# A change to a kernel

A Trainium2 kernel in raw Bass. Each change is traced through the code before it is run; then its result is given, and at the end why.

## The inputs

From the reference program:

~~~python
kernel_name = 'mk_gnn_resnorm_d1_gnn_r8_98109c'
_drawn_inputs = setup_inputs
def setup_inputs(seed: int=0):
    np.random.seed(seed)
    _w = jnp.asarray
    def _rec_inputs():
        import jax
        import jax.numpy as jnp
        _gk = jax.random.key(seed)
        x = -8.776e-05 + 1 * jax.random.normal(jax.random.fold_in(_gk, 1), (12500, 128), jnp.float32)
        src = jax.random.randint(jax.random.fold_in(_gk, 2), (400000,), 0, 12500, jnp.int32)
        dst = jnp.minimum((12500 * jax.random.uniform(jax.random.fold_in(_gk, 3), (400000,)) ** 2.0).astype(jnp.int32), 99999)
        _o = jnp.argsort(dst, stable=True)
        src = src[_o]
        dst = dst[_o]
        edge_weight = jax.random.uniform(jax.random.fold_in(_gk, 12), (400000,), jnp.float32, 0.0, 12)
        return (x, src, dst, edge_weight)
    x, src, dst, edge_weight = _rec_inputs()
    def _L0_gnn_setup():
        import jax, jax.numpy as jnp
        import numpy as np
        import math
        N_ATOMS = 5000
        HIDDEN = 128
        NUM_RBF = 50
        CUTOFF = 10.0
        N_EDGES = 80000
        key = jax.random.key(seed)
        ks = jax.random.split(key, 12)
        s = lambda fan_in: 1.0 / np.sqrt(fan_in)
        inp = {'h': jax.random.normal(ks[0], (N_ATOMS, HIDDEN), dtype=jnp.float32), 'edge_index': jax.random.randint(ks[1], (2, N_EDGES), 0, N_ATOMS, dtype=jnp.int64), 'distances': jax.random.uniform(ks[2], (N_EDGES,), dtype=jnp.float32) * 12.0, 'fw1': jax.random.uniform(ks[3], (NUM_RBF, HIDDEN), jnp.float32, -s(NUM_RBF), s(NUM_RBF)), 'fb1': jnp.zeros((HIDDEN,), jnp.float32), 'fw2': jax.random.uniform(ks[4], (HIDDEN, HIDDEN), jnp.float32, -s(HIDDEN), s(HIDDEN)), 'fb2': jnp.zeros((HIDDEN,), jnp.float32), 'pw': jax.random.uniform(ks[5], (HIDDEN, HIDDEN), jnp.float32, -s(HIDDEN), s(HIDDEN)), 'pb': jnp.zeros((HIDDEN,), jnp.float32), 'mw1': jax.random.uniform(ks[6], (HIDDEN, HIDDEN), jnp.float32, -s(HIDDEN), s(HIDDEN)), 'mb1': jnp.zeros((HIDDEN,), jnp.float32), 'mw2': jax.random.uniform(ks[7], (HIDDEN, HIDDEN), jnp.float32, -s(HIDDEN), s(HIDDEN)), 'mb2': jnp.zeros((HIDDEN,), jnp.float32)}
        return inp
    _L0_gnn_all = _L0_gnn_setup()
    _L0_gnn_in = {k: v for k, v in _L0_gnn_all.items() if k in ('fw1', 'fb1', 'fw2', 'fb2', 'pw', 'pb', 'mw1', 'mb1', 'mw2', 'mb2')}
    del _L0_gnn_all
    return {'x': x, 'src': src, 'dst': dst, 'edge_weight': edge_weight, 'L0_gnn_fw1': _L0_gnn_in['fw1'], 'L0_gnn_fb1': _L0_gnn_in['fb1'], 'L0_gnn_fw2': _L0_gnn_in['fw2'], 'L0_gnn_fb2': _L0_gnn_in['fb2'], 'L0_gnn_pw': _L0_gnn_in['pw'], 'L0_gnn_pb': _L0_gnn_in['pb'], 'L0_gnn_mw1': _L0_gnn_in['mw1'], 'L0_gnn_mb1': _L0_gnn_in['mb1'], 'L0_gnn_mw2': _L0_gnn_in['mw2'], 'L0_gnn_mb2': _L0_gnn_in['mb2']}
def setup_inputs(seed=0):
    import zlib
    import numpy as np
    out = dict(_drawn_inputs(seed))
    spreads = {'L0_gnn_fb1': (0.0, 0.8),
     'L0_gnn_fb2': (0.0, 0.346),
     'L0_gnn_pb': (0.0, 0.432),
     'L0_gnn_mb1': (0.0, 0.512),
     'L0_gnn_mb2': (0.0, 0.1)}
    factors = {'edge_weight': 4.688, 'L0_gnn_fw1': 8.0, 'L0_gnn_fw2': 7.36, 'L0_gnn_pw': 3.245}
    for name, (base, spread) in spreads.items():
        noise = np.random.default_rng([zlib.crc32(name.encode()), seed]).standard_normal(out[name].shape)
        drawn = base * np.exp(spread * noise) if base else spread * noise
        out[name] = jnp.asarray(drawn.astype(out[name].dtype))
    for name, factor in factors.items():
        out[name] = (out[name] * factor).astype(out[name].dtype)
    return out
~~~

## The kernel

This version passes the check below. Parts that the changes do not touch are left out, as marked.

~~~python
import math
from contextlib import ExitStack
import concourse.bass as bass
from concourse import mybir
F32, I32, I16, BF16 = mybir.dt.float32, mybir.dt.int32, mybir.dt.int16, mybir.dt.bfloat16
ALU, ACT, AX = mybir.AluOpType, mybir.ActivationFunctionType, mybir.AxisListType
NODES, HIDDEN, EDGES = 12500, 128, 400000
RBF, CUTOFF, EPS = 50, 10.0, 1e-5
WIDTH = CUTOFF / RBF * 0.5
P = 128
EDGE_COLS = 625
ROWS = EDGES // EDGE_COLS
ROW_GROUPS = ROWS // P
KEPT = 2 * P
ROW_SLOTS = KEPT + P
STEPS = EDGE_COLS.bit_length()
ID_BITS = NODES.bit_length()
ID_MASK = (1 << ID_BITS) - 1
TABLE_ROWS = NODES
FAR = 2 * CUTOFF
NO_NODE = 65536.0
# ... lines 22 to 27 stand in the diff
ALL_WINDOWS = AGG_COLS // WIDE
TILES = 564
MACROS = TILES // MACRO
GROUP_STARTS = (0, 96, 208, 320, 436, TILES)
GROUPS = len(GROUP_STARTS) - 1
GROUP_SIZES = [GROUP_STARTS[k + 1] - GROUP_STARTS[k] for k in range(GROUPS)]
UNITS = -(-TILES // UNIT)
SLOT_MACROS = 4
GATHERED_TILES = max(SLOT_MACROS * MACRO, 2 * UNIT)
def group_of(m):
    k = max(g for g in range(GROUPS) if GROUP_STARTS[g] <= MACRO * m)
    return k, MACRO * m - GROUP_STARTS[k]
ALL_TILES = EDGES // P
GENERAL_TILES = 125
ALL_GROUPS = ALL_TILES // GENERAL_TILES
ALL_UNITS = P // UNIT
CHUNK = 4
SLICE_NODES = P * CHUNK
SLICES = -(-NODES // SLICE_NODES)
CHUNK_ROWS = 125
CHUNK_NODES = CHUNK_ROWS * CHUNK
CHUNKS = NODES // CHUNK_NODES
NODE_AFTER = (30, 41, 50, 57, 64, 70, 75, 80, 85, 90, 94, 98, 102, 106, 109, 113,
              116, 120, 123, 126, 129, 132, 135, 138, 141)
LAST = CHUNKS - 1
ROOTS = ((0, 4), (4, 8), (8, 12), (12, 16), (16, 20), (20, 22), (22, 24), (24, 25))
BATCH_OF = [next(b for b, (lo, hi) in enumerate(ROOTS) if lo <= i < hi) for i in range(CHUNKS)]
RING = 8
FB2, MB2 = range(2)
N_BIAS = 2
CLEARED = 5
ROOT_MAGIC = 1595932665.0
ROOT_STEPS = ((0.703952253 * 2.38924456, -0.703952253), (1.5, -0.5))
COS = [(-1) ** k / math.factorial(2 * k) for k in range(9)]
N_DROP, N_SHIFT0, N_PAIR = 0, 3, 3 + STEPS
N_SPREAD, N_ENDS, N_FIND, N_ADDRESS = 3, 5, 6, 9
N_SELECT, N_ANGLE, N_COSINE, N_ROWS, N_TABLES = 18, 19, 20, 21, 23
def start_of(k):
    return GROUP_STARTS[k - 1] // MACRO - 3
def slice_rows(i):
    return min(SLICE_NODES, NODES - i * SLICE_NODES) // CHUNK
def is_last(i):
    return i % CHUNKS == LAST
def in_parts(rows):
    return [(0, rows)] if rows % 16 == 0 else [(0, rows // 16 * 16), (rows // 16 * 16, rows)]
def out_parts(i):
    return in_parts(CHUNK_ROWS) if is_last(i) else [(0, CHUNK_ROWS)]
def slice_transfers(i):
    return sum(len(in_parts(slice_rows(j))) for j in range(i % RING, i + 1, RING))
def out_transfers(i):
    return sum(len(out_parts(j)) for j in range(i % RING, i + 1, RING))
# ... lines 79 to 82 left out
def build(nc, x, src, dst, edge_weight, fw1, fb1, fw2, fb2, pw, pb, mw1, mb1, mw2, mb2, out):
    ctx = ExitStack()
    with ctx:
        def sb(name, shape, dtype=F32):
            return ctx.enter_context(nc.sbuf_tensor(name, shape, dtype))
# ... lines 88 to 110 left out
        iota_f = sb("iota_f", [P, WIDE])
# ... lines 112 to 132 left out
        bias_parts = sb("bias_parts", [1, 3, N_BIAS, P], BF16)
        bias_lanes = sb("bias_lanes", [P, N_BIAS, P], BF16)
        bias_rhs = sb("bias_rhs", [P, N_BIAS, CHUNK, P], BF16)
        one_lanes = sb("one_lanes", [P, P], BF16)
        near_dist = sb("near_dist", [P, 2, EDGE_COLS])
        near_ids = sb("near_ids", [P, EDGE_COLS], I32)
        src_in = sb("src_in", [P, EDGE_COLS], I32)
        dst_in = sb("dst_in", [P, EDGE_COLS], I32)
        pairs = sb("pairs", [P, ROW_SLOTS, 2], I32)
        pairs_f = pairs.bitcast(F32)
        drop = sb("drop", [P, EDGE_COLS])
        dropped = sb("dropped", [P, EDGE_COLS])
        move = sb("move", [P, EDGE_COLS], I16)
        moves_now = sb("moves_now", [P, EDGE_COLS], I16)
        ones_cols = sb("ones_cols", [P, EDGE_COLS])
        counts = sb("counts", [P, ROW_GROUPS])
        before = sb("before", [P, ROW_GROUPS + 1])
        spread = sb("spread", [P, P])
        ends = sb("ends", [P, ROWS])
        ended = sb("ended", [P, ROWS])
        row_at = sb("row_at", [P, 1])
        row_at_i = sb("row_at_i", [P, 1], I32)
        quad = sb("quad", [P, 4])
        splits = sb("splits", [P, 4])
        row_start = sb("row_start", [P, 1])
        address = sb("address", [P, 3])
        address_i = sb("address_i", [P, 3], I32)
        left = sb("left", [P, 1])
        held = sb("held", [P, 1])
        worse = sb("worse", [P, 1])
        bad = sb("bad", [P, 1])
        pieces = [sb(f"piece{i}", [P, P, 2], I32) for i in range(3)]
        piece_f = pieces[0].bitcast(F32)
        past_end = sb("past_end", [P, P])
        from_next = [sb(f"from_next{i}", [P, P], I32) for i in range(2)]
        row_dist = sb("row_dist", [P, P])
        row_cut = sb("row_cut", [P, P])
        row_src = sb("row_src", [P, P])
        row_dst = sb("row_dst", [P, P])
        row_int = sb("row_int", [P, 3, P], I32)
        row_a = sb("row_a", [P, P])
        row_b = sb("row_b", [P, P])
        row_min = sb("row_min", [P, 1])
        reach = sb("reach", [P, 1])
        src_tab = [sb(f"src_tab{i}", [P, P], I32) for i in range(2)]
        dst_tab = [sb(f"dst_tab{i}", [P, P]) for i in range(2)]
        cut_tab = [sb(f"cut_tab{i}", [P, P]) for i in range(2)]
        base_tab = [sb(f"base_tab{i}", [1, P], I32) for i in range(2)]
        outside_i = sb("outside_i", [P, 1], I32)
        dist_bc = sb("dist_bc", [P, 2, MACRO, 2 * P])
        square = sb("square", [P, MACRO * 2 * P])
# ... lines 184 to 191 stand in the diff
        x_t = sb("x_t", [P, 2, 512])
        node_act = sb("node_act", [P, CHUNK_NODES])
        stats = sb("stats", [P, CHUNK, 6])
        mean_var = sb("mean_var", [P, RING, CHUNK, 2])
        var_eps = sb("var_eps", [P, RING, CHUNK])
        var_i = var_eps.bitcast(I32)
        root = sb("root", [P, RING, CHUNK])
        root_i = root.bitcast(I32)
        root_sq = sb("root_sq", [P, RING, CHUNK])
        rstd = sb("rstd", [P, RING, CHUNK])
        shift = sb("shift", [P, RING, CHUNK])
        def bank(name):
            return ctx.enter_context(nc.psum_tensor(name, [P, 512], F32))
        ps_h = [bank("ps_h0"), bank("ps_h1")]
        ps_w = [bank("ps_w0"), bank("ps_w1")]
        ps_sum = [bank("ps_sum0"), bank("ps_sum1")]
        ps_rows = bank("ps_rows")
        ps_node = bank("ps_node")
        def node_bank(i):
            return ps_rows if is_last(i) else ps_node
        weights_loaded = sem("weights_loaded")
        biases_loaded = sem("biases_loaded")
        pb_loaded = sem("pb_loaded")
        biases_split = sem("biases_split")
        bias_placed = sem("bias_placed")
        biases_ready = sem("biases_ready")
        pw_loaded = sem("pw_loaded")
        const_built = sem("const_built")
        pool_step = sem("pool_step")
        dve_step = sem("dve_step")
        lanes_ready = sem("lanes_ready")
        banks_marked = sem("banks_marked")
        sums_cleared = sem("sums_cleared")
        dist_cleared = sem("dist_cleared")
        x_loaded = [sem(f"x_loaded{i}") for i in range(RING)]
        x_turned = sem("x_turned")
        x_t_ready = sem("x_t_ready")
        projected = sem("projected")
        proj_copied = sem("proj_copied")
        proj_stored = [sem(f"proj_stored{i}") for i in range(RING)]
        proj_table = sem("proj_table")
        edge_dist_loaded = sem("edge_dist_loaded")
        edge_ids_loaded = sem("edge_ids_loaded")
        edges_used = sem("edges_used")
        compacted = sem("compacted")
        rows_stored = sem("rows_stored")
        no_ends_stored = sem("no_ends_stored")
        row_counted = sem("row_counted")
        ends_spread = sem("ends_spread")
        ends_ready = sem("ends_ready")
# ... lines 242 to 248 left out
        class Pass:
            def __init__(self, name, slots):
# ... lines 251 to 263 left out
                self.msg_ready = sem(name + "_msg_ready")
                self.summed = sem(name + "_summed")
                self.added = sem(name + "_added")
        main = Pass("main", SLOT_MACROS)
        general = Pass("general", MACRO)
# ... lines 269 to 302 left out
        def _(sp):
# ... lines 304 to 394 left out
            for unit in range(UNITS):
# ... lines 396 to 398 left out
                k = group_of(min(MACRO * unit + MACRO, MACROS) - 1)[0]
# ... lines 400 to 402 left out
                load_unit(unit, unit % 2, main.dist_loaded, min(MACRO, MACROS - MACRO * unit))
# ... lines 404 to 406 left out
            for m in range(MACRO * UNITS - 10, MACROS + 4):
# ... lines 408 to 412 left out
            with sp.If(outside > 0):
                sp.wait_ge(main_over, 1)
                with sp.Fori(0, ALL_GROUPS) as k:
                    sp.wait_ge(general.tables_ready, k + 1)
# ... lines 417 to 420 left out
                    sp.wait_ge(general.squared, k * ALL_UNITS + 1)
                    sp.dma_start(tile_dist[0:P, :], row_dist[:, :]).then_inc(general_dist_stored, 16)
                    sp.wait_ge(general_dist_stored, 16 * (k + 1))
                    for q in range(ALL_UNITS):
                        sp.wait_ge(general.squared, k * ALL_UNITS + (q + 1))
                        load_unit(q, 0, general.dist_loaded)
# ... lines 427 to 437 left out
        def _(pool):
# ... lines 439 to 450 left out
            step(nc.gpsimd.tensor_copy(iota_f[:, :], iota_i[:, :]))
# ... lines 452 to 485 left out
            def gather_tile(table, c, slot, done):
                nc.gpsimd.indirect_dma_start(
                    out=gathered[:, slot, :], out_offset=None, in_=proj,
# ... lines 489 to 505 left out
            for m in range(MACROS):
# ... lines 507 to 510 left out
                if m >= SLOT_MACROS:
                    pool.wait_ge(main.msg_ready, m - SLOT_MACROS + 1)
                for t in range(MACRO):
                    gather_tile(src_tab[k % 2], c + t, MACRO * (m % SLOT_MACROS) + t,
                                main.gathered[m % SLOT_MACROS])
            pool.wait_ge(outside_ready, 1)
            outside = pool.value_load(outside_i[0:1, 0:1], min_val=0, max_val=2 * P)
            with pool.If(outside > 0):
                pool.wait_ge(main_over, 1)
                with pool.Fori(0, ALL_GROUPS) as k:
                    pool.wait_ge(general.tables_ready, k + 2)
                    for q in range(ALL_UNITS):
                        wait_apart(pool, general_slots_free, k * ALL_UNITS + (q + 1))
                        for j in range(MACRO):
                            for t in range(MACRO):
                                gather_tile(src_tab[0], UNIT * q + MACRO * j + t, MACRO * j + t,
                                            general.gathered[j])
        @block.scalar
        def _(act):
            for p in (main, general):
# ... lines 531 to 538 left out
            def put_bias(i):
                rows = slice_rows(i)
                nc.scalar.activation(ps_w[i % 2][0:rows, :].rearrange("p (j f) -> p j f", j=CHUNK),
# ... lines 542 to 553 left out
            for i in range(SLICES):
# ... lines 555 to 558 left out
                nc.scalar.activation(x_ring[0:rows, i % RING, :], ps_w[i % 2][0:rows, :], ACT.Copy)\
# ... lines 560 to 580 left out
            def silu(p, macro, parity):
                act.wait_ge(p.h_ready, macro + 1)
# ... lines 583 to 606 left out
            for m in range(MACROS):
# ... lines 608 to 612 left out
            for m in range(MACROS, MACROS + 4):
# ... lines 614 to 619 left out
            with act.If(outside > 0):
                with act.Fori(0, ALL_GROUPS * ALL_UNITS) as u:
                    radial(general, u, 0, 32 * (u + 1))
                    for j in range(MACRO):
                        silu(general, u * MACRO + j, j % 2)
                for i in range(CHUNKS, 2 * CHUNKS):
                    node_silu(i)
                    if not is_last(i):
                        normalise(i)
        @block.tensor
        def _(pe):
            pe.wait_ge(const_built, 2)
            for b in ps_w:
                for half in range(2):
                    last = nc.tensor.matmul(b[:, 2 * P * half:2 * P * (half + 1)], ident_halves[:, 0:P],
                                            ident_halves[:, 0:2 * P], start=(half == 0), stop=True,
                                            skip_group_check=True)
            last.then_inc(banks_marked, 1)
            def turn(i):
                pe.wait_ge(x_loaded[i % RING], 16 * slice_transfers(i))
                if i >= 2:
                    pe.wait_ge(x_t_ready, i - 1)
                rows = slice_rows(i)
                for t in range(CHUNK):
                    last = nc.tensor.transpose(ps_h[i % 2][:, t * rows:(t + 1) * rows],
                                               x_ring[0:rows, i % RING, t * P:(t + 1) * P], ident[0:rows, 0:rows])
                last.then_inc(x_turned, 1)
            def project(i):
                rows = slice_rows(i)
                pe.wait_ge(x_t_ready, i + 1)
                for t in range(CHUNK):
                    last = nc.tensor.matmul(ps_w[i % 2][0:rows, t * P:(t + 1) * P],
                                            x_t[:, i % 2, t * rows:(t + 1) * rows], pw_sb[:, :],
                                            start=False, stop=True, skip_group_check=True)
                last.then_inc(projected, 1)
            def spread_ends(g):
                pe.wait_ge(row_counted, g + 1)
                pe.wait_ge(main.tables_ready, g)
                nc.tensor.matmul(ps_rows[:, 0:P], all_ones[:, :], spread[:, :], start=True, stop=True)\
                  .then_inc(ends_spread, 1)
            def turn_src(p, k, tiles):
                pe.wait_ge(p.src_ready, k + 1)
                nc.tensor.transpose(ps_rows[:, 0:tiles], row_src[0:tiles, :], ident[0:tiles, 0:tiles])\
                  .then_inc(p.src_turned, 1)
            def turn_rows(p, k, tiles):
                pe.wait_ge(p.rows_ready, k + 1)
                for c, t in ((1, row_dst), (2, row_cut)):
                    last = nc.tensor.transpose(ps_rows[:, c * P:c * P + tiles], t[0:tiles, :], ident[0:tiles, 0:tiles])
                if p is main:
                    last = nc.tensor.transpose(ps_rows[0:1, 3 * P:3 * P + tiles], row_min[0:tiles, :],
                                               ident[0:tiles, 0:tiles])
                last.then_inc(p.turned, 1)
            def first_layer(p, n, parity, units):
                pe.wait_ge(p.rbf_ready, units)
                for half in range(2):
                    last = nc.tensor.matmul(ps_h[n % 2][:, 256 * half:256 * half + 256], fw1_halves[:, half, :],
                                            rbf[:, parity, n % MACRO, :], start=True, stop=True)
                last.then_inc(p.h_ready, 1)
            def second_layer(p, macro, n):
                pe.wait_ge(p.act_ready, macro + 1)
                nc.tensor.matmul(ps_w[n % 2][:, :], one_lanes[:, 0:P], bias_rhs[:, FB2, :, :],
                                 start=True, stop=False, skip_group_check=True)
                for t in range(MACRO):
                    last = nc.tensor.matmul(ps_w[n % 2][:, t * P:(t + 1) * P], act_t[:, n % 2, t * P:(t + 1) * P],
                                            fw2_sb[:, :], start=False, stop=True, skip_group_check=True)
                last.then_inc(p.w_ready, 1)
# ... lines 686 to 695 stand in the diff
                if i == LAST:
                    pe.wait_ge(outside_ready, 1)
                else:
                    pe.wait_ge(node_summed, i)
                first = i % CHUNKS * CHUNK_NODES
                nc.tensor.matmul(node_bank(i)[:, 0:CHUNK_NODES], mw1_sb[:, :], agg[:, first:first + CHUNK_NODES],
                                 start=True, stop=True).then_inc(node_h, 1)
            def node_second(i):
                pe.wait_ge(node_act_ready, i + 1)
                rows = CHUNK_ROWS
                nc.tensor.matmul(node_bank(i)[0:rows, :], one_lanes[:, 0:rows], bias_rhs[:, MB2, :, :],
                                 start=True, stop=False, skip_group_check=True)
                for t in range(CHUNK):
                    last = nc.tensor.matmul(node_bank(i)[0:rows, t * P:(t + 1) * P],
                                            node_act[:, t * rows:(t + 1) * rows], mw2_sb[:, :],
                                            start=False, stop=True, skip_group_check=True)
                last.then_inc(node_out, 1)
            def nodes(m):
                for i, after in enumerate(NODE_AFTER[:LAST]):
                    if m == after + 3:
                        node_second(i)
                    if m == after + 2:
                        pe.wait_ge(main.added, MACRO * after + 1)
                        node_first(i)
            turn(0)
            turn(1)
            pe.wait_ge(pw_loaded, 16)
            for i in range(SLICES):
                project(i)
                if i + 2 < SLICES:
                    turn(i + 2)
                if i == 1:
                    pe.wait_ge(const_built, 3)
                    spread_ends(0)
            turn_src(main, 0, GROUP_SIZES[0])
            turn_rows(main, 0, GROUP_SIZES[0])
            pe.wait_ge(weights_loaded, 16 * 8)
            pe.wait_ge(biases_ready, 1)
            def prepare(m):
                for k in range(1, GROUPS):
                    n = m - start_of(k)
                    if n == N_SPREAD + 1:
                        spread_ends(k)
                    elif n == N_ANGLE + 1:
                        turn_src(main, k, GROUP_SIZES[k])
                    elif n == N_ROWS + 1:
                        turn_rows(main, k, GROUP_SIZES[k])
            for m in range(start_of(1), 0):
                prepare(m)
            first_layer(main, 0, 0, 1)
            for m in range(MACROS):
# ... lines 747 to 761 stand in the diff
            node_second(LAST)
            pe.wait_ge(outside_ready, 1)
            outside = pe.value_load(outside_i[0:1, 0:1], min_val=0, max_val=2 * P)
            with pe.If(outside > 0):
                with pe.Fori(0, ALL_GROUPS) as k:
                    turn_src(general, k, P)
                    turn_rows(general, k, P)
                    for q in range(ALL_UNITS):
                        for j in range(MACRO):
                            macro = k * (P // MACRO) + (MACRO * q + j)
                            first_layer(general, j, 0, k * ALL_UNITS + (q + 1))
                            second_layer(general, macro, j)
                            wait_apart(pe, general.msg_ready, macro + 1)
                            with pe.Fori(0, ALL_WINDOWS) as w:
                                pe.wait_ge(wide_members, macro * ALL_WINDOWS + w + 1)
                                for t in range(MACRO):
                                    last = nc.tensor.matmul(
                                        ps_sum[0][:, 0:WIDE], message[:, j % 2, t * P:(t + 1) * P],
                                        gathered[:, UNIT + MACRO * t:UNIT + MACRO * (t + 1), :],
                                        start=(t == 0), stop=(t == MACRO - 1))
                                last.then_inc(general.summed, 1)
                pe.wait_ge(agg_done, 1)
                for i in range(CHUNKS, 2 * CHUNKS):
                    node_first(i)
                    node_second(i)
        @block.vector
        def _(dve):
            at = {"n": 0, "base": 0, "sem": dve_step}
            def step(ins):
                at["n"] += 1
                ins.then_inc(at["sem"], 1)
            def settle():
                if not isinstance(at["base"], int) or at["base"] + at["n"] > 0:
                    dve.wait_ge(at["sem"], at["base"] + at["n"])
            def done(ins):
                step(ins)
                settle()
            V = nc.vector
            for p in (main, general):
                dve.sem_inc(p.added, 1)
            dve.sem_inc(general_slots_free, 1)
            def split_biases():
                dve.wait_ge(biases_loaded, 16 * N_BIAS)
                done(V.tensor_copy(bias_parts[0:1, 0, :, :], bias_in[0:1, :, :]))
                done(V.tensor_tensor(bias_rest[0:1, :, :], bias_in[0:1, :, :], bias_parts[0:1, 0, :, :], ALU.subtract))
                done(V.tensor_copy(bias_parts[0:1, 1, :, :], bias_rest[0:1, :, :]))
                done(V.tensor_tensor(bias_rest[0:1, :, :], bias_rest[0:1, :, :], bias_parts[0:1, 1, :, :],
                                     ALU.subtract))
                done(V.tensor_copy(bias_parts[0:1, 2, :, :], bias_rest[0:1, :, :]))
                dve.sem_inc(biases_split, 1)
# ... lines 812 to 909 left out
            def choose_pieces():
                for c in range(2):
                    V.tensor_scalar(from_next[c][:, :], iota_f[:, 0:P], splits[:, c + 1:c + 2], None, ALU.is_ge)
                done(V.tensor_scalar(past_end[:, :], iota_f[:, 0:P], left[:, 0:1], FAR, ALU.is_ge, ALU.mult))
# ... lines 914 to 925 left out
            def tables_src(p):
                if p is main:
# ... lines 928 to 934 left out
            def tables_angle(p):
# ... lines 936 to 940 left out
                if p is main:
# ... lines 942 to 954 left out
            def tables_rows(p, k):
                step(V.scalar_tensor_tensor(out=row_cut[:, :], in0=row_dist[:, :], scalar=CUTOFF, in1=row_a[:, :],
                                            op0=ALU.is_le, op1=ALU.mult))
                if p is main:
# ... lines 959 to 961 left out
                    done(V.tensor_scalar(row_min[:, :], row_min[:, :], float(AGG_COLS - WINDOW), None, ALU.min))
# ... lines 963 to 965 left out
                if p is main:
                    done(V.scalar_tensor_tensor(out=row_b[:, :], in0=row_cut[:, :], scalar=0.0, in1=row_dst[:, :],
                                                op0=ALU.not_equal, op1=ALU.mult))
                    done(V.tensor_reduce(reach[:, :], row_b[:, :], op=ALU.max, axis=AX.X))
                    done(V.tensor_scalar(reach[:, :], reach[:, :], float(WINDOW), None, ALU.is_ge))
                    done(V.tensor_tensor(bad[:, :], bad[:, :], reach[:, :], ALU.max))
                    if MACRO * NODE_AFTER[0] < GROUP_STARTS[k + 1]:
                        dve.wait_ge(const_built, 4)
                        done(V.tensor_scalar(chunk_over[:, :], chunk_tile[:, :], first[:, k:k + 1], None, ALU.is_le))
                        done(V.tensor_reduce(chunks_over[:, :], chunk_over[:, :], op=ALU.add, axis=AX.X))
                        done(V.scalar_tensor_tensor(out=reach[:, :], in0=chunks_over[:, :], scalar=float(CHUNK_NODES),
                                                    in1=row_min[:, :], op0=ALU.mult, op1=ALU.is_gt))
                        done(V.tensor_tensor(bad[:, :], bad[:, :], reach[:, :], ALU.max))
            def take_tables(p, k, parity, tiles):
                dve.wait_ge(p.turned, k + 1)
                step(V.tensor_copy(dst_tab[parity][:, 0:tiles], ps_rows[:, P:P + tiles]))
                step(V.tensor_copy(cut_tab[parity][:, 0:tiles], ps_rows[:, 2 * P:2 * P + tiles]))
                if p is main:
                    step(V.tensor_copy(base_tab[parity][0:1, 0:tiles], ps_rows[0:1, 3 * P:3 * P + tiles]))
                settle()
                dve.sem_inc(p.tables_ready, 1)
            def prepare(k, n):
                if 0 <= n < 3:
                    drop_far(k, n)
                elif N_SHIFT0 <= n < N_PAIR:
                    shift_by(k, n - N_SHIFT0)
                elif n == N_PAIR:
                    pair_up(k)
                if n == N_SPREAD:
                    spread_counts(k)
                elif n == N_ENDS:
                    take_ends(k)
                elif n == N_FIND:
                    find_rows(k)
                elif n == N_ADDRESS:
                    address_pieces(k)
                    choose_pieces()
                    check_pieces(k)
                elif n == N_SELECT:
                    select_ids(k)
                    select_dist(k)
                elif n == N_ANGLE:
                    tables_src(main)
                    tables_angle(main)
                elif n == N_COSINE:
                    tables_cosine()
                elif n == N_ROWS:
                    take_src(main, k, k % 2, GROUP_SIZES[k])
                    tables_rows(main, k)
                elif n == N_TABLES:
                    take_tables(main, k, k % 2, GROUP_SIZES[k])
# ... lines 1017 to 1028 stand in the diff
                k, c = group_of(m)
                _, starts = nc.values_load_multi_w_load_instructions(
                    base_tab[k % 2][0:1, c:c + MACRO], engines=[mybir.EngineType.DVE], min_val=0,
                    max_val=AGG_COLS - WINDOW,
                    skip_runtime_bounds_check_because="targets are not negative, and tables_rows bounds their minimum from above")
                return starts
            def add_tile(m, t, start):
                if t == 0:
                    dve.wait_ge(main.summed, m + 1)
                dve.wait_ge(main.added, MACRO * m + t + 1)
                V.tensor_tensor(agg[:, bass.ds(start, WINDOW)], agg[:, bass.ds(start, WINDOW)],
                                ps_sum[m % 2][:, WINDOW * t:WINDOW * (t + 1)], ALU.add).then_inc(main.added, 1)
            def residual(i):
                dve.wait_ge(node_out, i + 1)
                dve.wait_ge(x_again[i % RING], 16 * (i // RING + 1))
                row = ring_of(i, 0, CHUNK_ROWS)
                V.scalar_tensor_tensor(out=row, in0=row, scalar=2.0, in1=node_bank(i)[0:CHUNK_ROWS, :],
                                       op0=ALU.mult, op1=ALU.add).then_inc(node_summed, 1)
            def statistics(i):
                dve.wait_ge(node_summed, i + 1)
                for t in range(CHUNK):
                    last = V.bn_stats(stats[:, t, :], x_ring[:, i % RING, t * P:(t + 1) * P])
                done(last)
                for t in range(CHUNK):
                    last = V.bn_aggr(mean_var[:, i % RING, t, :], stats[:, t, :])
                step(last)
            def roots(first, chunks):
                of = slice(first % RING, first % RING + chunks)
                settle()
                done(V.tensor_scalar(var_eps[:, of, :], mean_var[:, of, :, 1], EPS, None, ALU.add))
                done(V.tensor_scalar(root_i[:, of, :], var_i[:, of, :], -0.5, ROOT_MAGIC, ALU.mult, ALU.add))
                for n, (a, b) in enumerate(ROOT_STEPS):
                    done(V.tensor_tensor(root_sq[:, of, :], root[:, of, :], root[:, of, :], ALU.mult))
                    done(V.scalar_tensor_tensor(out=root_sq[:, of, :], in0=root_sq[:, of, :], scalar=b,
                                                in1=var_eps[:, of, :], op0=ALU.mult, op1=ALU.mult))
                    done(V.scalar_tensor_tensor(out=rstd[:, of, :] if n else root[:, of, :], in0=root_sq[:, of, :],
                                                scalar=a, in1=root[:, of, :], op0=ALU.add, op1=ALU.mult))
                done(V.scalar_tensor_tensor(out=shift[:, of, :], in0=mean_var[:, of, :, 0], scalar=-1.0,
                                            in1=rstd[:, of, :], op0=ALU.mult, op1=ALU.mult))
                dve.sem_inc(node_scaled, 1)
            def normalise(i):
                for t in range(CHUNK):
                    row = ring_of(i, 0, CHUNK_ROWS)[:, t * P:(t + 1) * P]
                    last = V.tensor_scalar(row, row, rstd[0:CHUNK_ROWS, i % RING, t:t + 1],
                                           shift[0:CHUNK_ROWS, i % RING, t:t + 1], ALU.mult, ALU.add)
                last.then_inc(last_normed, 1)
            def nodes(m):
                for i, after in enumerate(NODE_AFTER[:LAST - 1]):
                    if m == after + 4:
                        residual(i)
                        statistics(i)
                for lo, hi in ROOTS:
                    if hi < LAST and m == rooted(lo)[0]:
                        roots(lo, hi - lo)
            def prepare_first():
                drop_far(0, 0)
                dve.wait_ge(const_built, 1)
                drop_far(0, 1)
                step(V.memset(before[:, 0:1], 0.0))
                drop_far(0, 2)
                dve.wait_ge(const_built, 3)
                spread_counts(0)
                build_lanes()
                shift_by(0, 0)
                take_ends(0)
                find_rows(0)
                for n in range(1, STEPS):
                    shift_by(0, n)
                    if n == 5:
                        address_pieces(0)
                pair_up(0)
                build_scales()
                choose_pieces()
                check_pieces(0)
                split_biases()
                select_ids(0)
                tables_src(main)
                select_dist(0)
                tables_angle(main)
                take_src(main, 0, 0, GROUP_SIZES[0])
                tables_cosine()
                tables_rows(main, 0)
                take_tables(main, 0, 0, GROUP_SIZES[0])
                repeat_biases()
            prepare_first()
            for n in range(-start_of(1)):
                prepare(1, n)
# ... lines 1116 to 1124 stand in the diff
                if m == FLAGGED_AT:
                    settle()
                    dve.sem_inc(beyond_flagged, 1)
                if m == FLAGGED_AT + 4:
                    dve.wait_ge(beyond_counted, 1)
# ... lines 1130 to 1146 stand in the diff
            residual(LAST)
            statistics(LAST)
            roots(LAST, 1)
            normalise(LAST)
            dve.wait_ge(main.added, MACRO * MACROS + 1)
            dve.sem_inc(main_over, 1)
            at["sem"], at["n"], at["base"] = general_step, 0, 0
            outside = dve.value_load(outside_i[0:1, 0:1], min_val=0, max_val=2 * P)
            with dve.If(outside > 0):
                done(V.memset(agg[:, :], 0.0))
                done(V.memset(row_dist[:, :], FAR))
                done(V.memset(row_int[:, :, :], 0))
                dve.sem_inc(general.tables_ready, 1)
                with dve.Fori(0, ALL_GROUPS) as k:
                    at["n"], at["base"] = 0, k * DVE_GENERAL_STEPS + 3
                    dve.wait_ge(general_rows_loaded, 48 * (k + 1))
                    tables_src(general)
                    tables_angle(general)
                    take_src(general, k, 0, P)
                    tables_cosine()
                    tables_rows(general, k)
                    take_tables(general, k, 0, P)
# ... lines 1169 to 1175 stand in the diff
                            with dve.Fori(0, ALL_WINDOWS) as w:
                                now = macro * ALL_WINDOWS + w
                                for t in range(MACRO):
                                    last = V.tensor_scalar(
                                        gathered[:, UNIT + MACRO * t:UNIT + MACRO * (t + 1), :]
                                        .rearrange("p a b -> p (a b)"), iota_f[:, 0:WIDE],
                                        dst_left[:, t:t + 1], cut_tab[0][:, c + t:c + t + 1],
                                        ALU.is_equal, ALU.mult)
                                last.then_inc(wide_members, 1)
                                dve.wait_ge(general.summed, now + 1)
                                dve.wait_ge(general.added, now + 1)
                                V.tensor_tensor(agg[:, bass.ds(w * WIDE, WIDE)], agg[:, bass.ds(w * WIDE, WIDE)],
                                                ps_sum[0][:, 0:WIDE], ALU.add).then_inc(general.added, 1)
                                V.tensor_scalar(dst_left[:, :], dst_left[:, :], -float(WIDE), None, ALU.add)\
                                 .then_inc(wide_moved, 1)
                                dve.wait_ge(wide_moved, now + 1)
                                dve.wait_ge(general.added, now + 2)
                        dve.sem_inc(general_slots_free, 1)
                    assert at["n"] == DVE_GENERAL_STEPS, at["n"]
                dve.sem_inc(agg_done, 1)
                at["sem"], at["n"], at["base"] = node_step, 0, 0
                for i in range(CHUNKS, 2 * CHUNKS):
                    residual(i)
                    statistics(i)
                    roots(i, 1)
                    if is_last(i):
                        normalise(i)
DVE_GENERAL_STEPS = 54
_INS = ["x", "src", "dst", "edge_weight", "L0_gnn_fw1", "L0_gnn_fb1", "L0_gnn_fw2", "L0_gnn_fb2", "L0_gnn_pw",
        "L0_gnn_pb", "L0_gnn_mw1", "L0_gnn_mb1", "L0_gnn_mw2", "L0_gnn_mb2"]
def kernel(**inputs):
    import numpy as _np
    import concourse.bacc as _bacc
    from concourse import mybir as _mybir
    from concourse.bass_utils import run_bass_kernel_spmd as _run
    nc = _bacc.Bacc("TRN2", target_bir_lowering=False, num_devices=1)
    arrays, args = {}, []
    for name in _INS:
        a = _np.ascontiguousarray(inputs[name])
        arrays[f"in_{name}"] = a
        args.append(nc.dram_tensor(f"in_{name}", a.shape, _mybir.dt.from_np(a.dtype), kind="ExternalInput").ap())
    args.append(nc.dram_tensor("out_nodes", (NODES, HIDDEN), F32, kind="ExternalOutput").ap())
    build(nc, *args)
    r = _run(nc, [arrays], core_ids=[0])
    return _np.asarray(r.results[0]["out_nodes"])
~~~

## The check

Each version is built for the chip and then run in the instruction-level simulator with its race detector on. The run must end, and the outputs must be finite and agree with the reference within bounds. A version can fail by a data race, a semaphore race, a deadlock, NaN or inf, wrong values, a read of memory that it has not written, or a refusal by the build. The simulator fills memory that was never written with NaN and refuses most reads of bytes that still belong to an earlier tile. The race detector takes semaphore waits and drains, with what follows from them, as order. Queue order serves between TensorE's matmuls and transposes, except in the row-tile case below; on another engine it does not order a compute instruction's write after an earlier compute instruction's read, whatever the distance. It also counts as data races, when nothing orders them, two engines on one PSUM bank and 32-partition quadrant, reads included; two matmuls from different row tiles of one tiling mode into one bank and quadrant; and two Pool instructions in which different Q7 cores both read or both write the same 16 partitions, the cores being counted from each operand's start partition. A wait on an engine's compute instruction covers its earlier compute instructions. Most reads of SBUF or PSUM bytes last written under another tensor's name are refused, padding included.

## Change 1, to the kernel above

~~~diff
--- before.py
+++ after.py
@@ -22,6 +22,7 @@
 NO_ROW = 1.0e6
 MACRO = 4
 UNIT = 4 * MACRO
+SUM_LAG = 2
 WINDOW = 64
 AGG_COLS = 12800
 WIDE = 512
@@ -184,8 +185,8 @@
         rbf = sb("rbf", [P, 2, MACRO, 2 * P])
         act_t = sb("act_t", [P, 2, 512])
         gathered = sb("gathered", [P, GATHERED_TILES, P])
-        message = sb("message", [P, 2, 512])
-        member = sb("member", [P, 2, MACRO, WINDOW])
+        message = sb("message", [P, SUM_LAG + 1, 512])
+        member = sb("member", [P, SUM_LAG + 1, MACRO, WINDOW])
         dst_left = sb("dst_left", [P, MACRO])
         agg = sb("agg", [P, AGG_COLS])
         x_ring = sb("x_ring", [P, RING, 512])
@@ -686,10 +687,11 @@
             def sum_tiles(m):
                 pe.wait_ge(main.msg_ready, m + 1)
                 if m >= 2:
-                    pe.wait_ge(main.added, MACRO * (m - 1))
+                    pe.wait_ge(main.added, MACRO * (m - 1) + 1)
+                b = m % (SUM_LAG + 1)
                 for t in range(MACRO):
                     last = nc.tensor.matmul(ps_sum[m % 2][:, WINDOW * t:WINDOW * (t + 1)],
-                                            message[:, m % 2, t * P:(t + 1) * P], member[:, m % 2, t, :],
+                                            message[:, b, t * P:(t + 1) * P], member[:, b, t, :],
                                             start=True, stop=True)
                 last.then_inc(main.summed, 1)
             def node_first(i):
@@ -747,15 +749,16 @@
                 if m + 1 < MACROS:
                     first_layer(main, m + 1, (m + 1) // MACRO % 2, (m + 1) // MACRO + 1)
                 second_layer(main, m, m)
-                if m >= 1:
-                    sum_tiles(m - 1)
+                if m >= SUM_LAG:
+                    sum_tiles(m - SUM_LAG)
                 prepare(m)
                 nodes(m)
                 if m == FLAGGED_AT + 2:
                     pe.wait_ge(beyond_flagged, 1)
                     nc.tensor.matmul(ps_rows[:, 0:1], all_ones[:, :], bad[:, :], start=True, stop=True)\
                       .then_inc(beyond_counted, 1)
-            sum_tiles(MACROS - 1)
+            for m in range(MACROS - SUM_LAG, MACROS):
+                sum_tiles(m)
             node_second(LAST - 1)
             pe.wait_ge(main.added, MACRO * MACROS + 1)
             node_first(LAST)
@@ -1017,12 +1020,12 @@
             def make_member(m, t):
                 k, c = group_of(m)
                 c += t
-                V.tensor_scalar(member[:, m % 2, t, :], iota_f[:, 0:WINDOW], dst_tab[k % 2][:, c:c + 1],
+                V.tensor_scalar(member[:, m % (SUM_LAG + 1), t, :], iota_f[:, 0:WINDOW], dst_tab[k % 2][:, c:c + 1],
                                 cut_tab[k % 2][:, c:c + 1], ALU.is_equal, ALU.mult)
-            def messages(p, macro, n, slot, gathers):
+            def messages(p, macro, n, into, slot, gathers):
                 dve.wait_ge(p.w_ready, macro + 1)
                 dve.wait_ge(p.gathered[slot], gathers)
-                V.tensor_tensor(message[:, n % 2, :], ps_w[n % 2][:, :],
+                V.tensor_tensor(message[:, into, :], ps_w[n % 2][:, :],
                                 gathered[:, MACRO * slot:MACRO * (slot + 1), :].rearrange("p t f -> p (t f)"),
                                 ALU.mult).then_inc(p.msg_ready, 1)
             def window_starts(m):
@@ -1116,9 +1119,9 @@
             dve.wait_ge(sums_cleared, CLEARED)
             for t in range(MACRO):
                 make_member(0, t)
-            starts = window_starts(0)
+            starts = {0: window_starts(0)}
             for m in range(MACROS - 1):
-                messages(main, m, m, m % SLOT_MACROS, 64 * (m // SLOT_MACROS + 1))
+                messages(main, m, m, m % (SUM_LAG + 1), m % SLOT_MACROS, 64 * (m // SLOT_MACROS + 1))
                 for k in range(1, GROUPS):
                     prepare(k, m - start_of(k))
                 nodes(m)
@@ -1130,17 +1133,17 @@
                     done(V.tensor_copy(outside_i[:, :], ps_rows[:, 0:1]))
                     dve.sem_inc(outside_ready, 1)
                 for t in range(MACRO):
-                    if m >= 1:
-                        add_tile(m - 1, t, before_starts[t])
+                    if m >= SUM_LAG:
+                        add_tile(m - SUM_LAG, t, starts[m - SUM_LAG][t])
                     make_member(m + 1, t)
-                before_starts = starts
-                starts = window_starts(m + 1)
+                starts[m + 1] = window_starts(m + 1)
             m = MACROS - 1
             for t in range(MACRO):
-                add_tile(m - 1, t, before_starts[t])
-            messages(main, m, m, m % SLOT_MACROS, 64 * (m // SLOT_MACROS + 1))
-            for t in range(MACRO):
-                add_tile(m, t, starts[t])
+                add_tile(m - SUM_LAG, t, starts[m - SUM_LAG][t])
+            messages(main, m, m, m % (SUM_LAG + 1), m % SLOT_MACROS, 64 * (m // SLOT_MACROS + 1))
+            for n in range(m - SUM_LAG + 1, m + 1):
+                for t in range(MACRO):
+                    add_tile(n, t, starts[n][t])
             residual(LAST - 1)
             statistics(LAST - 1)
             roots(LAST - 2, 2)
@@ -1169,7 +1172,7 @@
                     for q in range(ALL_UNITS):
                         for j in range(MACRO):
                             macro = k * (P // MACRO) + (MACRO * q + j)
-                            messages(general, macro, j, j, 64 * (k * ALL_UNITS + (q + 1)))
+                            messages(general, macro, j, j % 2, j, 64 * (k * ALL_UNITS + (q + 1)))
                             c = UNIT * q + MACRO * j
                             done(V.tensor_copy(dst_left[:, :], dst_tab[0][:, c:c + MACRO]))
                             dve.sem_inc(paused, 1)
~~~

### Trace

1. The diff in order.
- Constants: `SUM_LAG = 2`.
- SBUF: `message` goes from 2 to 3 slots and `member` from 2 to 3 slots, adding 2048 + 1024 bytes per partition.
- `sum_tiles`: the `main.added` threshold rises by 1, and the slot is `b = m % 3`. The banks stay `ps_sum[m % 2]`.
- PE main loop: `sum_tiles(m - 2)` replaces `sum_tiles(m - 1)`, and the tail runs `sum_tiles(139)` and `sum_tiles(140)`.
- `make_member` and `messages`: the slot index becomes `m % 3`, or an `into` argument. The bank read is still `ps_w[n % 2]`.
- DVE loop: `add_tile(m - 2, ...)`, with `starts` as a dict. The tail adds 138, sends message 140, then adds 139 and 140.
- General path: passes `j % 2` as `into`.

2. Does the new `added` threshold fit? `dve.sem_inc(p.added, 1)` starts the semaphore at 1, and each `add_tile` adds 1. After all adds of macro m-2 the value is 1 + 4(m-1), exactly the new wait. `sum_tiles(2)` waits for 5, meaning that the four adds of macro 0 are complete. So `ps_sum[0]` is rewritten only after its readers. `sum_tiles(140)` waits for 557, meaning that adds through 138 are done. `MACROS` = 141, so the final wait 565 = 1 + 564 also holds.

3. Are `message` slots reused safely? `messages(3)` writes slot 0, last read by `sum_tiles(0)`. DVE iteration 2 runs `add_tile(0, 0)`, whose `dve.wait_ge(main.summed, 1)` comes earlier on the same engine. Mid-loop, `messages(70)` writes slot 1, read by `sum_tiles(67)`, and iteration 69 waited for summed 68. For the tail, `messages(140)` follows slot 2's reader `sum_tiles(137)`, for which iteration 139 waited at summed 138. These are ordered.

4. Are `member` slots safe? In iteration m, `make_member(m + 1, t)` writes slot (m+1)%3, last read by `sum_tiles(m - 2)`. `add_tile(m - 2, 0)` waits for summed m-1 immediately before. At m = 2, `make_member(3, 0)` follows the wait for summed 1. For m = 0 and 1 the targets are slots 1 and 2, which have had no earlier reader. Members of macro m+1 precede `messages(m + 1)` on DVE, so the PE's `msg_ready` wait covers them.

5. Can the lag close a cycle? PE iteration m issues `second_layer(m)` before `sum_tiles(m - 2)`. DVE `messages(m)` needs only that layer and the gathers. The adds of m-2 need `sum_tiles(m - 2)`, which needs msg_ready m-1 and the adds of m-4, both in earlier DVE iterations. In the tail, `sum_tiles(139)` needs the adds of 137 (DVE iteration 139), then `sum_tiles(140)` needs the adds of 138, issued before `messages(140)`. No cycle appears.

6. Do the node readers of `agg` keep their order? At PE m = after+2, the wait `MACRO * after + 1` asks for adds through after-1. DVE makes those in iteration after+1, fed by PE's `sum_tiles(after - 1)` in its iteration after+1. For after = 30, PE iteration 32 waits for 121, reachable. The order and the threshold hold.

7. `ps_w` keeps two banks. What orders its rewrite after its DVE read? The reader is `V.tensor_tensor(message[:, into, :], ps_w[n % 2][:, :], ...)`, incrementing `msg_ready`. The next writer of that bank is `second_layer(m)` against the read by `messages(m - 2)`. Inside `second_layer` the only wait is `pe.wait_ge(p.act_ready, macro + 1)`. Before the change, PE iteration m-1 ended with `sum_tiles(m - 2)`, whose `pe.wait_ge(main.msg_ready, m - 1)` covered that read. After it, PE iteration m-1 runs `sum_tiles(m - 3)`, waiting only for msg_ready m-2, which covers `messages(m - 3)` and no later one. The `added` wait there reaches only adds of m-5, which DVE makes before `messages(m - 2)`.

8. First trips by hand. PE iterations 0 and 1 contain no `sum_tiles`. `second_layer(2)` rewrites `ps_w[0]`, read by `messages(0)`. Another wait may help: `start_of(1)` = -3, so PE `prepare(1)` has n = 4 and calls `spread_ends(1)`, waiting `row_counted` 2. DVE reaches `spread_counts(1)` at its m = 0, n = 3, after `messages(0)`. If the unprinted body increments `row_counted` there, as its name and the PE wait suggest, m = 2 is covered by accident.

9. At m = 3, `second_layer(3)` rewrites `ps_w[1]`, read by `messages(1)`. PE iteration 2 has `sum_tiles(0)` with msg_ready 1, covering `messages(0)` only. `prepare(2)` gives n = 5, which matches none of PE's `N_SPREAD + 1` = 4, `N_ANGLE + 1` = 20, `N_ROWS + 1` = 22. `first_layer(4)` waits rbf_ready 2, a once-per-unit event whose producer chain is partly unprinted. Should that cover m = 3, `second_layer(4)` against `messages(2)` and `second_layer(5)` against `messages(3)` have no new unit to wait for. `sum_tiles(1)` and `sum_tiles(2)` give only msg_ready 2 and 3, one short each time.

10. Could ACT carry the order? `silu` begins with `act.wait_ge(p.h_ready, macro + 1)`, and its remaining lines are left out. Its data are `ps_h` and `act_t`, whose other user is PE, so nothing printed calls for `msg_ready` there. The Pool's `msg_ready` wait at m - 4 feeds `gathered`, which DVE waits on, not PE. At a middle trip, m = 60, the read by `messages(58)` meets `second_layer(60)` after only msg_ready 58. At the last, m = 140, PE has msg_ready 138 while the read in question is message 139.

11. What kind of fault is that? It is a PE write and a DVE read of the same bank and all four quadrants with nothing ordering them. The Trainium skill's PSUM page says that the hardware does not arbitrate such accesses and that they must be guarded by semaphore per bank and quadrant. The matmul with `start=True` overwrites the very data read, so it is a data race even without simultaneous cycles.

12. Remaining places. `starts` keeps three live groups of four register values at a load instead of two; the register limit is not printed. The SBUF total cannot be formed from the printed lines. The general path waits `general.msg_ready, macro + 1` before the next `second_layer`, so its `ps_w` use is ordered, and `j % 2` matches PE's read slot.

13. Weighing: slots, thresholds and tails of the lagged sum close. The `ps_w` reuse lost the `msg_ready` wait that the earlier sum supplied, and it is one message short in nearly every trip. The forecast is a data race on `ps_w`, first around macros 3 to 5. An unseen wait, such as one inside `silu`, could avert it. Wrong values would be a schedule-dependent consequence and rank below.

Verdict before the run: it fails with a data race (chance of passing: 12 in 100).

### Result

The version failed with a data race.

~~~text
PsumBankConflict: PSUM bank conflict (core 0): PE WRITE(ps_w1) and the earlier DVE READ(ps_w1) both use PSUM bank 3, partitions 0-31, and nothing orders them: the earlier instruction is DVE instruction #149 and engine PE is only synchronized with DVE instructions through #144.
Prior Instruction I-8349 : DVE TensorTensor wait:S[main_gathered1]>=64 out=[dt.float32@message_set+512:[[1536, 128], [1, 512]]] in=[dt.float32@ps_w1_set:[[512, 128], [1, 512]], dt.float32@gathered_set+512:[[4096, 128], [1, 512]]] op=AluOpType.mult  update:S[main_msg_ready]++1
Current Instruction I-4475 :  PE Matmult wait:S[main_act_ready]>=4 out=[dt.float32@ps_w1_set:[[512, 128], [1, 512]]] in=[dt.bfloat16@bias_rhs_set:[[1024, 128], [1, 512]], dt.bfloat16@one_lanes_set:[[128, 128], [1, 128]]] start_tensor_calc=True stop_tensor_calc=False tile_size=(128, 128) tile_position=(0, 0) 
~~~

## Trying a fix

Steps 7 and 9 found this fault: PE's Matmult, waiting `main_act_ready` 4, is `second_layer(3)` writing `ps_w1`; DVE #149, the TensorTensor, is `messages(1)`; PE is synchronized only through #144. A repair must restore message m-1 before `second_layer(m)`; the general path keeps its own wait.

~~~diff
--- before.py
+++ after.py
@@ -749,4 +749,6 @@
                 if m + 1 < MACROS:
                     first_layer(main, m + 1, (m + 1) // MACRO % 2, (m + 1) // MACRO + 1)
+                if m >= 2:
+                    pe.wait_ge(main.msg_ready, m - 1)
                 second_layer(main, m, m)
                 if m >= SUM_LAG:
~~~

The count m - 1 includes `messages(m - 2)`, the last reader of the bank that `second_layer(m)` rewrites. DVE sends that message two iterations earlier and needs only `second_layer(m - 2)`, so no cycle closes. No memory is added. A second hidden race is possible, but the lagged slots and thresholds agree. Chance of passing: 86 in 100.

The patched version passed the check.

The pass confirms the order on `ps_w` and that the early trips hold for the checker, where the forecast leaned on unprinted `prepare` lines; the patched version was not run on a chip. It cures the fault and keeps the lagged sums; PE only gives up running ahead of that DVE read. "message m-1" is false if read as an index: count m-1 covers `messages(m - 2)`. "needs only `second_layer(m - 2)`" is too narrow: `messages(m - 2)` also needs its gathers and follows the DVE work before it. The printed adds in that work need sums that PE issues before `second_layer(m)`, so they close no cycle. The wait could also stand inside `second_layer`, for `main` only.

## Why change 1 failed

The deciding rule, from the Trainium skill's PSUM page, is that two engines on one bank and quadrant must be ordered by semaphore. Before the change the guard was borrowed from the `msg_ready` wait of the sum one iteration earlier. A chip would be open to harm: nothing holds the matmul back until the read ends, and colliding readers mostly get wrong data. Actual timing on a chip was not run.

The trace in hindsight. The forecast was right, and by the real cause. Step 7 decided it.

Step 10 is false in "the read in question is message 139": the read before `second_layer(140)` is `messages(138)`, which needs count 139 against the 138 seen. Its middle trip is false too: `NODE_AFTER` holds 57, so PE's `nodes(59)` waits for `main.added` 229, the adds through macro 56. DVE makes those in iteration 58, after `messages(58)`, so that wait orders the read before `second_layer(60)`. Trip 61 has no such node wait: `nodes(60)` makes no wait on `main.added`, and `sum_tiles(58)` gives count 59 where `messages(59)` needs 60.

Steps 8, 9 and 10 leaned on left-out lines. The result settles macro 3: neither `rbf_ready` 2 nor the hidden part of `silu` orders the old read before it. That the first report is at macro 3 fits step 8's guess that `row_counted` covered macro 2, but does not prove it. The patched version's pass bears out steps 2 to 6 for the checker, and step 12's register and space doubts did not materialise.

To carry over. When a consumer stage is delayed by one more iteration, list every buffer whose reuse relied on that stage's wait, including PSUM banks that the stage itself does not touch, and recount the threshold seen before each rewrite.
